# A change to a kernel

A Trainium2 kernel in raw Bass. Each change is traced through the code before it is run; then its result is given, and at the end why.

## The inputs

The reference program's inputs, by name, type and shape:

~~~text
x: float32 [128, 64, 128]
adj: float32 [64, 64]
L0_gnn_Wg0: float32 [128, 128]
L0_gnn_bg0: float32 [128]
L0_gnn_Wg1: float32 [128, 128]
L0_gnn_bg1: float32 [128]
L0_gnn_Wih: float32 [4, 512, 128]
L0_gnn_Whh: float32 [4, 512, 128]
L0_gnn_bih: float32 [4, 512]
L0_gnn_bhh: float32 [4, 512]
L0_ffn_router_w: float32 [32, 128]
L0_ffn_router_b: float32 [32]
L0_ffn_W1: float32 [32, 128, 32]
L0_ffn_b1: float32 [32, 32]
L0_ffn_W2: float32 [32, 32, 128]
L0_ffn_b2: float32 [32, 128]
L1_gnn_W1: float32 [128, 128]
L1_gnn_b1: float32 [128]
L1_gnn_W2: float32 [128, 128]
L1_gnn_b2: float32 [128]
L1_ffn_Wg: float32 [128, 8]
L1_ffn_bg: float32 [8]
L1_ffn_W1: float32 [8, 128, 512]
L1_ffn_b1: float32 [8, 512]
L1_ffn_W2: float32 [8, 512, 128]
L1_ffn_b2: float32 [8, 128]
~~~

## The kernel

This version passes the check below. Parts that the changes do not touch are left out, as marked.

~~~python
from contextlib import ExitStack
import concourse.bass as bass
from concourse import mybir
F32 = mybir.dt.float32
BF16 = mybir.dt.bfloat16
I32 = mybir.dt.int32
ALU = mybir.AluOpType
ACT = mybir.ActivationFunctionType
AX = mybir.AxisListType
P = 128
D = 128
NODES = 64
BATCH = 128
TOK = BATCH * NODES
TILE = 512
NT = TOK // TILE
GROUP = 4
SKIPS = 4
AFTER = 3
E0, H0 = 32, 32
C0 = E0 * H0 // P
E1, H1 = 8, 512
C1 = H1 // P
EPS = 1e-5
SHIFTS = 24
PASSES = 6
PASSES_LSTM = 4
LEAF = 16
SWEEPS = 7
BIG = 2.0 ** 100
class Chain:
    def __init__(self, engine, sem):
        self.engine, self.sem, self.n = engine, sem, 0
    def made(self, ins):
        self.n += 1
        ins.then_inc(self.sem, 1)
        return self.n
    def wait(self, n):
        self.engine.wait_ge(self.sem, n)
    def __call__(self, ins):
        self.wait(self.made(ins))
    def restart(self):
        self.engine.sem_clear(self.sem)
        self.n = 0
def build(nc, xT, adj, adjT, wg, bg0, bg1, wihT, whhT, bih, bhh, rwT, rb, f0w1, f0b1, f0w2, f0b2,
          g1w, g1b1, g1b2, wgate, bgate, f1w1, f1b1, f1w2, f1b2, outT):
    with ExitStack() as ctx:
        def sb(name, shape, dt=F32):
            return ctx.enter_context(nc.sbuf_tensor(name, shape, dt))
        def sem(name):
            return ctx.enter_context(nc.semaphore(name))
        X = sb("X", [P, TOK])
        Hh = sb("Hh", [P, TOK])
        WG = sb("WG", [P, 2, D])
        BG = sb("BG", [P, 2, D])
        WL = sb("WL", [P, 2, SKIPS, 4, D])
        WIH, WHH = WL[:, 0], WL[:, 1]
        BL = sb("BL", [P, 2, SKIPS, 4])
        RW = sb("RW", [P, E0])
        RB = sb("RB", [P, E0])
        W10 = sb("W10", [P, C0, P])
        B10 = sb("B10", [P, C0])
        W20 = sb("W20", [P, C0, D])
# ... lines 64 to 67 left out
        WGATE = sb("WGATE", [P, E1])
        BGATE = sb("BGATE", [P, E1])
        W11 = sb("W11", [P, E1, H1])
        B11 = sb("B11", [P, E1, C1])
        W21 = sb("W21", [P, E1, C1, D])
# ... lines 73 to 76 left out
        ident_b = sb("ident_b", [P, P], BF16)
        ones = sb("ones", [P, P])
        mean_w = sb("mean_w", [P, P])
        iota_e = sb("iota_e", [P, E0])
        iota_k = sb("iota_k", [NODES, SHIFTS])
        iota_p = sb("iota_p", [NODES, 1])
        eps_c = sb("eps_c", [P, 1])
        neg_sel = sb("neg_sel", [E0, C0, P], BF16)
        sel1 = sb("sel1", [3 * E1, E1, P], BF16)
        MIX_A = sb("MIX_A", [P, P])
        MIX_U = sb("MIX_U", [P, P])
        MIX_UT = sb("MIX_UT", [P, P])
        CX = sb("CX", [P, GROUP, TILE])
        SQ = sb("SQ", [P, GROUP, TILE])
        RS = sb("RS", [P, GROUP, TILE])
        NX = sb("NX", [P, GROUP, TILE])
        PS = ctx.enter_context(nc.psum_tensor("PS", [P, 8, TILE], F32))
        LG = sb("LG", [P, GROUP * 4, E0])
        EQ0 = sb("EQ0", [P, GROUP * 4, E0])
        ONE0 = sb("ONE0", [P, GROUP * 4, E0])
        M16 = sb("M16", [P, 6, GROUP * 4])
        OHT = RS[0:E0, :, :]
        NOT0 = WL[0:E0].rearrange("p a s g d -> p (a s g d)").bitcast(BF16)
        ONE1 = sb("ONE1", [P, 2, GROUP * 4, E1])
        WD = sb("WD", [P, 2, GROUP * 4, E1])
        GW3 = sb("GW3", [P, GROUP * 4, E1, 3], BF16)
        WT3 = sb("WT3", [3 * E1, GROUP, TILE], BF16)
        WB, PR = SQ[:, 0:2, :], SQ[:, 2:4, :]
        BLS = sb("BLS", [P, SKIPS, 4])
        GT = (CX, SQ)
        CC, TC, HS = RS[:, 0:2, :], RS[:, 2:4, :], NX[:, 0:2, :]
# ... lines 108 to 110 left out
        ADJ = sb("ADJ", [NODES, NODES])
        ADJT = sb("ADJT", [NODES, NODES])
        mix_zero = sem("mix_zero")
        WLOADS = [
# ... lines 115 to 122 left out
        N_LOADS = len(WLOADS) + 2
        AQ = sb("AQ", [NODES, 2 * NODES])
        COL = sb("COL", [NODES, 2])
        RHS = sb("RHS", [NODES, NODES + 1])
        ROWS = sb("ROWS", [NODES, NODES + 1])
        sc = sb("sc", [NODES, 24])
        VC = sb("VC", [NODES, 4])
        ROWT = sb("ROWT", [NODES, 3, NODES])
        NE2 = sb("NE2", [NODES, 2, NODES])
        TMP = sb("TMP", [NODES, 2, NODES])
        SCRATCH = sb("SCRATCH", [NODES, 15 * 3 * NODES])
        XB = SCRATCH[:, 0:NODES * SHIFTS].rearrange("p (i k) -> p i k", k=SHIFTS)
        LAM = sb("LAM", [NODES, SHIFTS])
        REC = sb("REC", [NODES, SHIFTS])
        ZZ = sb("ZZ", [NODES, 2, NODES])
        V6 = sb("V6", [NODES, 3, 2])
        AE = sb("AE", [NODES, 3])
        SC3 = sb("SC3", [NODES, 3, 3])
        lf = sb("lf", [NODES, 42, LEAF + 1])
        UU = sb("UU", [NODES, 2, NODES])
# ... lines 143 to 148 left out
        N_CONST = 1
        S = {}
        LN = "mean cent sq var sd rec norm "
        for st, names in (("g0", LN + "y1 y1s m1 g y2 y2s m2 out"),
                          ("f0", "res " + LN + "kept lg lgs small oh ohT nots flags hid act o fin relu room bank out"),
                          ("g1", LN + "y1 y1s m1 g y2 y2s m2 out"),
                          ("f1", LN + "lg lgs small gap sig w3 wT wTs hid act wb wbs o prod out")):
            for n in names.split():
                S[st, n] = sem(f"{st}_{n}")
        L = {(p, n): sem(f"lstm{p}_{n}") for p in range(1, SKIPS + 1) for n in ("gate", "act", "fc", "ig", "c", "tc", "h")}
        stored = sem("stored")
        block = ctx.enter_context(nc.Block())
        def tok(t, n=TILE):
            return bass.ds(t * TILE, n)
        def plan(p):
            windows = NODES // p
            batches = {1: 8, 2: 16, 3: 16, 4: 32}[p]
            return windows, batches, BATCH // batches // 2
        def window(p, tile, t):
            windows, batches, _ = plan(p)
            view = Hh[:, bass.ds(tile * (batches * NODES), batches * NODES)].rearrange("q (b n) -> q b n", n=NODES)
            return view[:, :, t:t + (windows - 1) * p + 1:p]
        def wide(x, p):
            windows, batches, _ = plan(p)
            return x[:, 0:windows * batches].rearrange("q (b w) -> q b w", w=windows)
        GATES = (0, 2, 1, 3)
        @block.sync
        def _(sp):
            sp.dma_start(ADJ[:, :], adj).then_inc(ld_adj, 16)
            sp.dma_start(ADJT[:, :], adjT).then_inc(ld_adj, 16)
            for k in range(4):
                sp.dma_start(X[:, k * TOK // 4:(k + 1) * TOK // 4], xT[:, k * TOK // 4:(k + 1) * TOK // 4])\
                  .then_inc(ld_x, 16)
            for dst, src in WLOADS:
                sp.dma_start(dst, src).then_inc(ld_w, 16)
            sp.wait_ge(mix_zero, 1)
            for r in range(2):
                blk = slice(r * NODES, (r + 1) * NODES)
                sp.dma_start(MIX_A[blk, blk], adjT).then_inc(ld_w, 16)
            sp.wait_ge(mixes_ready, 1)
            for m, (mix, u) in enumerate(((MIX_U, 0), (MIX_UT, 1))):
                for r in range(2):
                    blk = slice(r * NODES, (r + 1) * NODES)
                    sp.dma_start(mix[blk, blk], UU[:, u, :]).then_inc(mixes_ready, 16)
            with sp.Fori(0, NT) as t:
                sp.wait_ge(S["f1", "out"], t + 1)
                sp.dma_start(outT[:, tok(t)], X[:, tok(t)]).then_inc(stored, 16)
            sp.wait_ge(stored, 16 * NT)
        @block.gpsimd
        def _(pool):
# ... lines 199 to 208 left out
            g.memset(sel1[:, :, :], 1.0)
# ... lines 210 to 227 left out
            ch(g.affine_select(out=sel1[:, :, :], in_=sel1[:, :, :], compare_op=ALU.is_ge, fill=0.0, base=0,
                               pattern=[[-3, E1], [0, P]], channel_multiplier=1))
            ch(g.affine_select(out=sel1[:, :, :], in_=sel1[:, :, :], compare_op=ALU.is_gt, fill=0.0, base=3,
                               pattern=[[3, E1], [0, P]], channel_multiplier=-1))
            g.drain().then_inc(consts, 1)
            g.nop().then_inc(mix_zero, 1)
            for p in range(1, SKIPS + 1):
                windows, batches, pairs = plan(p)
# ... lines 236 to 257 left out
            with pool.Fori(0, NT // GROUP) as i:
                for u in range(GROUP):
                    pool.wait_ge(S["f0", "norm"], i * GROUP + u + 1)
                    g.tensor_copy(Hh[:, tok(i * GROUP + u)], NX[:, u, :]).then_inc(S["f0", "kept"], 1)
            g.nop().then_inc(S["f0", "room"], GROUP)
            with pool.Fori(0, NT // GROUP) as i:
                for u in range(GROUP):
                    t = i * GROUP + u
                    pool.wait_ge(S["f0", "relu"], i * GROUP + u + 1)
                    g.tensor_tensor(X[:, tok(t)], X[:, tok(t)], SQ[:, u, :], ALU.add).then_inc(S["f0", "room"], 1)
            pool.wait_ge(S["f0", "room"], GROUP + NT)
            g.nop().then_inc(S["f0", "out"], 1)
        @block.vector
        def _(dve):
            v = nc.vector
            ch = Chain(dve, eig_v)
            dve.wait_ge(consts, N_CONST)
            dve.wait_ge(ld_adj, 32)
            pe_n = [0]
            act_n = [0]
            def ask_pe(ins):
                pe_n[0] += 1
                ins.then_inc(eig_req, 1)
                dve.wait_ge(eig_pe, pe_n[0])
            def root_twice(ins, x, out, tmp):
                act_n[0] += 1
                ins.then_inc(eig_sq, 1)
                dve.wait_ge(eig_act, act_n[0])
                ch(v.reciprocal(tmp, out))
                ch(v.scalar_tensor_tensor(out, tmp, x, out, ALU.mult, ALU.add))
            def s(k):
                return sc[:, k:k + 1]
            def absolute(out, x):
                return v.scalar_tensor_tensor(out, x, -1.0, x, ALU.mult, ALU.max)
# ... lines 292 to 344 left out
            DR, ER, EP = ROWT[:, 0, :], ROWT[:, 1, :], ROWT[:, 2, :]
# ... lines 346 to 357 left out
            def lrow(k, a=0, b=LEAF):
                return lf[:, k, a:b]
            def one(k):
                return lf[:, k, 0:1]
# ... lines 362 to 497 left out
            def at(st, n, g, u=0, per=1):
                dve.wait_ge(S[st, n], g * (GROUP * per) + u + 1)
            def whole(st, n, g):
                dve.wait_ge(S[st, n], g * GROUP + GROUP)
            def centre(st, g):
                for u in range(GROUP):
                    at(st, "mean", g, u)
                    v.tensor_tensor(CX[:, u, :], X[:, tok(g * GROUP + u)], PS[:, u, :], ALU.subtract)\
                     .then_inc(S[st, "cent"], 1)
            def normalise(st, g):
                for u in range(GROUP):
                    at(st, "sd", g, u)
                    v.reciprocal(RS[:, u, :], RS[:, u, :]).then_inc(S[st, "rec"], 1)
                for u in range(GROUP):
                    at(st, "rec", g, u)
                    v.tensor_tensor(NX[:, u, :], CX[:, u, :], RS[:, u, :], ALU.mult).then_inc(S[st, "norm"], 1)
            def blocks(x):
                return x.rearrange("p (q d) -> p q d", q=TILE // P)
            def row_bias(row):
                return row.unsqueeze(1).to_broadcast([P, TILE // P, D])
# ... lines 518 to 528 left out
            def first_of(eq, one, width, peak, source, small):
                iota = iota_e[:, 0:width].unsqueeze(1).to_broadcast([P, GROUP * 4, width])
                def spread(x):
                    return x.unsqueeze(2).to_broadcast([P, GROUP * 4, width])
                small(v.tensor_reduce(M16[:, peak, :], source, AX.X, ALU.max))
                small(v.tensor_tensor(eq, source, spread(M16[:, peak, :]), ALU.is_ge))
                small(v.tensor_tensor(eq, eq, iota, ALU.mult))
                small(v.tensor_reduce(M16[:, 5, :], eq, AX.X, ALU.min))
                small(v.tensor_tensor(one, spread(M16[:, 5, :]), iota, ALU.is_equal))
# ... lines 538 to 558 left out
            CUTS = slice(LEAF - 1, 3 * LEAF, LEAF)
            BELOW = slice(LEAF, 3 * LEAF + 1, LEAF)
            def three(k, per=1):
                return SCRATCH[:, k * 3 * NODES:(k + per) * 3 * NODES].rearrange("p (m j) -> p m j", m=3)
            D3, E3, P3, NE3, QQ, RR = three(0), three(1), three(2), three(3, 2), three(5, 2), three(7, 2)
            GM, EQ, CD, CU, ZD, ZU = (three(k) for k in range(9, 15))
# ... lines 565 to 587 left out
            def ends(t, i):
                return t[:, :, i:2 * NODES - i:last - 2 * i]
# ... lines 590 to 627 left out
            def cut(c, torn, sign, live):
                ch(v.tensor_scalar(s(6), ER[:, c:c + 1], 0.0, 0.5, ALU.is_ge, ALU.subtract))
                ch(v.tensor_scalar(s(6), s(6), 2.0, None, ALU.mult))
                ch(v.scalar_tensor_tensor(s(7), ZD[:, 0, c + 1:c + 2], s(6), ZD[:, 0, c:c + 1], ALU.mult, ALU.add))
                ch(v.tensor_scalar(sign, s(7), 0.0, 0.5, ALU.is_lt, ALU.subtract))
                ch(absolute(ZU[:, 0, 0:2], ZD[:, torn, c:c + 2]))
                ch(v.tensor_reduce(s(7), ZU[:, 0, 0:2], AX.X, ALU.max))
                ch(v.tensor_tensor(s(7), s(7), ER[:, c:c + 1], ALU.mult))
                ch(absolute(s(7), s(7)))
                ch(v.tensor_tensor(live, s(7), s(18), ALU.is_gt))
# ... lines 638 to 644 left out
            def choose(out, a, b, flag):
                ch(v.tensor_tensor(s(2), a, b, ALU.subtract))
                ch(v.scalar_tensor_tensor(out, s(2), flag, b, ALU.mult, ALU.add))
# ... lines 648 to 658 left out
            with dve.Fori(0, NT // GROUP) as g:
                centre("g1", g)
                normalise("g1", g)
                for u in range(GROUP):
                    at("g1", "y1", g, u)
                    v.tensor_copy(SQ[:, u, :], PS[:, u, :]).then_inc(S["g1", "y1s"], 1)
                for u in range(GROUP):
                    at("g1", "y2", g, u)
                    v.tensor_tensor(blocks(SQ[:, u, :]), blocks(PS[:, u, :]), row_bias(G1B2[:, :]), ALU.add)\
                     .then_inc(S["g1", "y2s"], 1)
                for u in range(GROUP):
                    t = g * GROUP + u
                    at("g1", "m2", g, u)
                    v.tensor_tensor(X[:, tok(t)], X[:, tok(t)], PS[:, 4 + u, :], ALU.add).then_inc(S["g1", "out"], 1)
            dve.wait_ge(S["g1", "out"], NT)
            with dve.Fori(0, NT // GROUP) as g:
                dve.sem_clear(S["f1", "small"])
                centre("f1", g)
                normalise("f1", g)
                lg = LG[:, :, 0:E1]
                for u in range(GROUP):
                    at("f1", "lg", g, u)
                    v.tensor_tensor(lg[:, 4 * u:4 * u + 4, :], PS[:, u, 0:4 * E1].rearrange("p (q e) -> p q e", q=4),
                                    BGATE[:, :].unsqueeze(1).to_broadcast([P, 4, E1]), ALU.add)\
                     .then_inc(S["f1", "lgs"], 1)
                whole("f1", "lgs", g)
                small = Chain(dve, S["f1", "small"])
                one, two = ONE1[:, 0, :, :], ONE1[:, 1, :, :]
                first_of(EQ0[:, :, 0:E1], one, E1, 0, lg, small)
                small(v.scalar_tensor_tensor(lg, one, -3e38, lg, ALU.mult, ALU.add))
                first_of(EQ0[:, :, 0:E1], two, E1, 1, lg, small)
                v.tensor_tensor(M16[:, 2, :], M16[:, 0, :], M16[:, 1, :], ALU.subtract).then_inc(S["f1", "gap"], 1)
                dve.wait_ge(S["f1", "sig"], g * 2 + 2)
                for k in range(2):
                    small(v.tensor_tensor(WD[:, k, :, :], ONE1[:, k, :, :],
                                          M16[:, 3 + k, :].unsqueeze(2).to_broadcast([P, GROUP * 4, E1]), ALU.mult))
                wd, rest = WD[:, 0, :, :], WD[:, 1, :, :]
                small(v.tensor_tensor(wd, wd, rest, ALU.add))
                small(v.tensor_copy(GW3[:, :, :, 0], wd))
                small(v.tensor_tensor(rest, wd, GW3[:, :, :, 0], ALU.subtract))
                small(v.tensor_copy(GW3[:, :, :, 1], rest))
                small(v.tensor_tensor(rest, rest, GW3[:, :, :, 1], ALU.subtract))
                v.tensor_copy(GW3[:, :, :, 2], rest).then_inc(S["f1", "w3"], 1)
                for u in range(GROUP):
                    at("f1", "wT", g, u)
                    v.tensor_copy(WT3[:, u, :], PS[0:3 * E1, 4 + u, :]).then_inc(S["f1", "wTs"], 1)
                for u in range(GROUP):
                    t = g * GROUP + u
                    for e in range(E1):
                        k = u * E1 + e
                        at("f1", "o", g, k, E1)
                        at("f1", "wbs", g, k, E1)
                        v.scalar_tensor_tensor(PR[:, e % 2, :], PS[:, 6 + e % 2, :], B21[:, e:e + 1], WB[:, e % 2, :],
                                               ALU.add, ALU.mult).then_inc(S["f1", "prod"], 1)
                        at("f1", "prod", g, k, E1)
                        last = v.tensor_tensor(X[:, tok(t)], X[:, tok(t)], PR[:, e % 2, :], ALU.add)
                        if e == E1 - 1:
                            last.then_inc(S["f1", "out"], 1)
        @block.scalar
        def _(act):
            a = nc.scalar.activation
            for n in range(1 + NODES - 2):
                act.wait_ge(eig_sq, n + 1)
                x, out = (sc[:, 3:4], sc[:, 4:5]) if n == 0 else (sc[:, 8:9], sc[:, 9:10])
                a(out, x, ACT.Sqrt).then_inc(eig_act, 1)
            def at(st, n, g, u=0, per=1):
                act.wait_ge(S[st, n], g * (GROUP * per) + u + 1)
            def squares(st, g):
                for u in range(GROUP):
                    at(st, "cent", g, u)
                    a(SQ[:, u, :], CX[:, u, :], ACT.Square).then_inc(S[st, "sq"], 1)
            def deviations(st, g):
                for u in range(GROUP):
                    at(st, "var", g, u)
                    a(RS[:, u, :], PS[:, 4 + u, :], ACT.Sqrt, bias=eps_c[:, 0:1]).then_inc(S[st, "sd"], 1)
# ... lines 734 to 774 left out
            with act.Fori(0, NT // GROUP) as g:
# ... lines 776 to 778 left out
                for k in range(GROUP * C0 + AFTER):
# ... lines 780 to 785 left out
                    if k >= C0 + AFTER - 1 and (k - AFTER + 1) % C0 == 0:
# ... lines 787 to 790 left out
                        at("f0", "relu", g, u)
                        nc.scalar.nop().then_inc(S["f0", "bank"], 1)
            act.wait_ge(eig_sq, NODES)
            a(SC3[:, 1, :], SC3[:, 0, :], ACT.Sqrt).then_inc(eig_act, 1)
            with act.Fori(0, NT // GROUP) as g:
                squares("g1", g)
                deviations("g1", g)
                for u in range(GROUP):
                    at("g1", "m1", g, u)
                    a(RS[:, u, :], PS[:, 4 + u, :], ACT.Relu, bias=G1B1[:, 0:1]).then_inc(S["g1", "g"], 1)
            with act.Fori(0, NT // GROUP) as g:
                squares("f1", g)
                deviations("f1", g)
                act.wait_ge(S["f1", "gap"], g + 1)
                a(M16[:, 3, :], M16[:, 2, :], ACT.Sigmoid).then_inc(S["f1", "sig"], 1)
                a(M16[:, 4, :], M16[:, 2, :], ACT.Sigmoid, scale=-1.0).then_inc(S["f1", "sig"], 1)
                for k in range(GROUP * E1 * C1):
                    ke, e, c = k // C1, (k // C1) % E1, k % C1
                    if c == 0:
                        at("f1", "wb", g, ke, E1)
                        if ke >= 2:
                            at("f1", "prod", g, ke - 2, E1)
                        a(WB[:, e % 2, :], PS[:, 4 + e % 2, :], ACT.Copy).then_inc(S["f1", "wbs"], 1)
                    at("f1", "hid", g, k, E1 * C1)
                    if ke >= 1:
                        at("f1", "o", g, ke - 1, E1)
                    a(CX[:, k % 4, :], PS[:, k % 4, :], ACT.Gelu, bias=B11[:, e, c:c + 1]).then_inc(S["f1", "act"], 1)
        @block.tensor
        def _(pe):
# ... lines 820 to 823 left out
            def asked():
                requests[0] += 1
                pe.wait_ge(eig_req, requests[0])
            asked()
            mm(PS[0:NODES, 0, 0:NODES], ones[0:NODES, 0:NODES], TMP[:, 1, :], start=True, stop=True).then_inc(eig_pe, 1)
            for _ in range(NODES - 2):
                asked()
# ... lines 831 to 838 left out
            def at(st, n, g, u=0, per=1):
                pe.wait_ge(S[st, n], g * (GROUP * per) + u + 1)
            def moments(st, g):
                for u in range(GROUP):
                    mm(PS[:, u, :], mean_w[:, :], X[:, tok(g * GROUP + u)], start=True, stop=True)\
                        .then_inc(S[st, "mean"], 1)
                for u in range(GROUP):
                    at(st, "sq", g, u)
                    mm(PS[:, 4 + u, :], mean_w[:, :], SQ[:, u, :], start=True, stop=True).then_inc(S[st, "var"], 1)
            def by_tokens(st, g, src, ready, weight, bank, made):
                for u in range(GROUP):
                    at(st, ready, g, u)
                    for q in range(TILE // P):
                        last = mm(PS[:, bank + u, q * P:(q + 1) * P], src[:, u, q * P:(q + 1) * P], weight,
                                  start=True, stop=True)
                    last.then_inc(S[st, made], 1)
            def gnn(st, weights, mixes):
                with pe.Fori(0, NT // GROUP) as g:
                    moments(st, g)
                    by_tokens(st, g, NX, "norm", weights[:, 0, :], 0, "y1")
                    by_tokens(st, g, SQ, "y1s", mixes[0][:, :], 4, "m1")
                    by_tokens(st, g, RS, "g", weights[:, 1, :], 0, "y2")
                    by_tokens(st, g, SQ, "y2s", mixes[1][:, :], 4, "m2")
                    at(st, "out", g, GROUP - 1)
# ... lines 863 to 906 left out
            with pe.Fori(0, NT // GROUP) as g:
                LAG = 2
                for k in range(GROUP * C0 + LAG):
# ... lines 910 to 916 left out
                    if k >= LAG:
# ... lines 918 to 924 left out
                        if c == C0 - 1:
                            at("f0", "flags", g, u)
                            mm(PS[:, 4 + u, :], B20[:, :], OHT[:, u, :], start=False, stop=True)\
                                .then_inc(S["f0", "fin"], 1)
            pe.wait_ge(S["f0", "bank"], GROUP + NT)
            asked()
            mm(PS[0:NODES, 0, 0:NODES], VC[:, 0:1].broadcast_to(sq), I64, start=True, stop=True).then_inc(eig_pe, 1)
            asked()
            mm(PS[0:NODES, 0, 0:NODES], ZZ[:, 0, :], I64, start=True, stop=True).then_inc(eig_pe, 1)
            asked()
            mm(PS[0:NODES, 1, 0:NODES], QT, ZZ[:, 1, :], start=True, stop=True)
            mm(PS[0:NODES, 1, NODES:2 * NODES], ZZ[:, 1, :], QT, start=True, stop=True).then_inc(eig_pe, 1)
            pe.wait_ge(S["f0", "out"], 1)
            pe.wait_ge(mixes_ready, 1 + 4 * 16)
            gnn("g1", G1W, (MIX_U, MIX_UT))
            with pe.Fori(0, NT // GROUP) as g:
                moments("f1", g)
                for u in range(GROUP):
                    at("f1", "norm", g, u)
                    for q in range(TILE // P):
                        last = mm(PS[:, u, q * E1:(q + 1) * E1], NX[:, u, q * P:(q + 1) * P], WGATE[:, :],
                                  start=True, stop=True)
                    last.then_inc(S["f1", "lg"], 1)
                pe.wait_ge(S["f1", "w3"], g + 1)
                for u in range(GROUP):
                    for q in range(TILE // P):
                        last = mm(PS[0:3 * E1, 4 + u, q * P:(q + 1) * P],
                                  GW3[:, 4 * u + q, :, :].rearrange("p e k -> p (e k)"), ident_b[:, :],
                                  start=True, stop=True)
                    last.then_inc(S["f1", "wT"], 1)
                pe.wait_ge(S["f1", "wTs"], g * GROUP + GROUP)
                LAG = 3
                for k in range(GROUP * E1 * C1 + LAG):
                    if k < GROUP * E1 * C1:
                        ke, u, e, c = k // C1, k // C1 // E1, (k // C1) % E1, k % C1
                        if c == 0:
                            if ke >= 2:
                                at("f1", "wbs", g, ke - 2, E1)
                            mm(PS[:, 4 + e % 2, :], sel1[:, e, :], WT3[:, u, :], start=True, stop=True)\
                                .then_inc(S["f1", "wb"], 1)
                        if k >= 4:
                            at("f1", "act", g, k - 4, E1 * C1)
                        mm(PS[:, k % 4, :], W11[:, e, c * P:(c + 1) * P], NX[:, u, :], start=True, stop=True)\
                            .then_inc(S["f1", "hid"], 1)
                    if k >= LAG:
                        j = k - LAG
                        ke, u, e, c = j // C1, j // C1 // E1, (j // C1) % E1, j % C1
                        if c == 0 and ke >= 2:
                            at("f1", "prod", g, ke - 2, E1)
                        at("f1", "act", g, j, E1 * C1)
                        last = mm(PS[:, 6 + e % 2, :], W21[:, e, c, :], CX[:, j % 4, :], start=(c == 0), stop=(c == C1 - 1))
                        if c == C1 - 1:
                            last.then_inc(S["f1", "o"], 1)
                at("f1", "out", g, GROUP - 1)
def kernel(x, adj, L0_gnn_Wg0, L0_gnn_bg0, L0_gnn_Wg1, L0_gnn_bg1, L0_gnn_Wih, L0_gnn_Whh, L0_gnn_bih, L0_gnn_bhh,
           L0_ffn_router_w, L0_ffn_router_b, L0_ffn_W1, L0_ffn_b1, L0_ffn_W2, L0_ffn_b2, L1_gnn_W1, L1_gnn_b1,
           L1_gnn_W2, L1_gnn_b2, L1_ffn_Wg, L1_ffn_bg, L1_ffn_W1, L1_ffn_b1, L1_ffn_W2, L1_ffn_b2):
    import numpy as np
    import concourse.bacc as bacc
    from concourse.bass_utils import run_bass_kernel_spmd
    def n(a):
        return np.asarray(a)
    def lstm_w(w):
        return n(w).transpose(2, 0, 1).reshape(D, SKIPS, 4, D)
    def lstm_b(b):
        return n(b).reshape(SKIPS, 4, D).transpose(2, 0, 1)
    arrays = dict(
        xT=n(x).reshape(TOK, D).T, adj=n(adj), adjT=n(adj).T,
        wg=np.stack([n(L0_gnn_Wg0), n(L0_gnn_Wg1)], axis=1), bg0=n(L0_gnn_bg0), bg1=n(L0_gnn_bg1),
        wihT=lstm_w(L0_gnn_Wih), whhT=lstm_w(L0_gnn_Whh), bih=lstm_b(L0_gnn_bih), bhh=lstm_b(L0_gnn_bhh),
        rwT=n(L0_ffn_router_w).T, rb=n(L0_ffn_router_b),
        f0w1=n(L0_ffn_W1).transpose(1, 0, 2).reshape(D, C0, P),
        f0b1=n(L0_ffn_b1).reshape(C0, P).T,
        f0w2=n(L0_ffn_W2).reshape(C0, P, D).transpose(1, 0, 2), f0b2=n(L0_ffn_b2),
        g1w=np.stack([n(L1_gnn_W1), n(L1_gnn_W2)], axis=1), g1b1=n(L1_gnn_b1).reshape(D, 1), g1b2=n(L1_gnn_b2),
        wgate=n(L1_ffn_Wg), bgate=n(L1_ffn_bg),
        f1w1=n(L1_ffn_W1).transpose(1, 0, 2), f1b1=n(L1_ffn_b1).reshape(E1, C1, P).transpose(2, 0, 1),
        f1w2=n(L1_ffn_W2).reshape(E1, C1, P, D).transpose(2, 0, 1, 3), f1b2=n(L1_ffn_b2).T,
    )
    arrays = {k: np.ascontiguousarray(a) for k, a in arrays.items()}
    nc = bacc.Bacc("TRN2", target_bir_lowering=False, num_devices=1)
    args = [nc.dram_tensor(k, a.shape, mybir.dt.from_np(a.dtype), kind="ExternalInput").ap()
            for k, a in arrays.items()]
    args.append(nc.dram_tensor("outT", (D, TOK), F32, kind="ExternalOutput").ap())
    build(nc, *args)
    r = run_bass_kernel_spmd(nc, [arrays], core_ids=[0])
    return np.ascontiguousarray(r.results[0]["outT"].T).reshape(BATCH, NODES, D)
~~~

## The check

Each version is built for the chip and then run in the instruction-level simulator with its race detector on. The run must end, and the outputs must be finite and agree with the reference within bounds. A version can fail by a data race, a semaphore race, a deadlock, NaN or inf, wrong values, a read of memory that it has not written, or a refusal by the build. The simulator fills memory that was never written with NaN and refuses most reads of bytes that still belong to an earlier tile.

## Change 1, to the kernel above

~~~diff
--- before.py
+++ after.py
@@ -3,6 +3,7 @@
 from concourse import mybir
 F32 = mybir.dt.float32
 BF16 = mybir.dt.bfloat16
+F32R = mybir.dt.float32r
 I32 = mybir.dt.int32
 ALU = mybir.AluOpType
 ACT = mybir.ActivationFunctionType
@@ -14,6 +15,8 @@
 TOK = BATCH * NODES
 TILE = 512
 NT = TOK // TILE
+RING = 4
+LAG = 3
 GROUP = 4
 SKIPS = 4
 AFTER = 3
@@ -50,26 +53,31 @@
         def sem(name):
             return ctx.enter_context(nc.semaphore(name))
         X = sb("X", [P, TOK])
-        Hh = sb("Hh", [P, TOK])
+        with ExitStack() as first:
+            Hh, WL, W11, W21, W10, W20 = (first.enter_context(nc.sbuf_tensor(name, shape, F32)) for name, shape in (
+                ("Hh", [P, TOK]),
+                ("WL", [P, 2, SKIPS, 4, D]),
+                ("W11", [P, E1, H1]), ("W21", [P, E1, C1, D]),
+                ("W10", [P, C0, P]), ("W20", [P, C0, D])))
+        W11H, W21H = sb("W11H", [P, E1, H1], F32R), sb("W21H", [P, E1, C1, D], F32R)
+        W11L = sb("W11L", [P, E1, H1], F32R)
+        NXH, NXL = sb("NXH", [P, GROUP, TILE], F32R), sb("NXL", [P, GROUP, TILE], F32R)
+        HIDH, HIDL = sb("HIDH", [P, RING, TILE], F32R), sb("HIDL", [P, RING, TILE], F32R)
+        W21L = sb("W21L", [P, E1, C1, D], F32R)
         WG = sb("WG", [P, 2, D])
         BG = sb("BG", [P, 2, D])
-        WL = sb("WL", [P, 2, SKIPS, 4, D])
         WIH, WHH = WL[:, 0], WL[:, 1]
         BL = sb("BL", [P, 2, SKIPS, 4])
         RW = sb("RW", [P, E0])
         RB = sb("RB", [P, E0])
-        W10 = sb("W10", [P, C0, P])
         B10 = sb("B10", [P, C0])
-        W20 = sb("W20", [P, C0, D])
         B20 = sb("B20", [E0, D])
         G1W = sb("G1W", [P, 2, D])
         G1B1 = sb("G1B1", [P, 1])
         G1B2 = sb("G1B2", [P, D])
         WGATE = sb("WGATE", [P, E1])
         BGATE = sb("BGATE", [P, E1])
-        W11 = sb("W11", [P, E1, H1])
         B11 = sb("B11", [P, E1, C1])
-        W21 = sb("W21", [P, E1, C1, D])
         B21 = sb("B21", [P, E1])
         ident = sb("ident", [P, P])
         anti = sb("above", [NODES, NODES])
@@ -82,7 +90,7 @@
         iota_p = sb("iota_p", [NODES, 1])
         eps_c = sb("eps_c", [P, 1])
         neg_sel = sb("neg_sel", [E0, C0, P], BF16)
-        sel1 = sb("sel1", [3 * E1, E1, P], BF16)
+        sel1 = sb("sel1", [P, GROUP, E1, P], BF16)
         MIX_A = sb("MIX_A", [P, P])
         MIX_U = sb("MIX_U", [P, P])
         MIX_UT = sb("MIX_UT", [P, P])
@@ -97,10 +105,10 @@
         M16 = sb("M16", [P, 6, GROUP * 4])
         OHT = RS[0:E0, :, :]
         NOT0 = WL[0:E0].rearrange("p a s g d -> p (a s g d)").bitcast(BF16)
-        ONE1 = sb("ONE1", [P, 2, GROUP * 4, E1])
-        WD = sb("WD", [P, 2, GROUP * 4, E1])
-        GW3 = sb("GW3", [P, GROUP * 4, E1, 3], BF16)
-        WT3 = sb("WT3", [3 * E1, GROUP, TILE], BF16)
+        ONE1, WD = (ONE0[:, 8 * k:8 * k + 8, :].rearrange("p b e -> p (b e)")
+                    .rearrange("p (k b e) -> p k b e", k=2, b=GROUP * 4) for k in range(2))
+        GW3 = sb("GW3", [P, TILE // P, GROUP, 32], BF16)
+        WT3 = sb("WT3", [P, TILE], BF16)
         WB, PR = SQ[:, 0:2, :], SQ[:, 2:4, :]
         BLS = sb("BLS", [P, SKIPS, 4])
         GT = (CX, SQ)
@@ -152,7 +160,7 @@
         for st, names in (("g0", LN + "y1 y1s m1 g y2 y2s m2 out"),
                           ("f0", "res " + LN + "kept lg lgs small oh ohT nots flags hid act o fin relu room bank out"),
                           ("g1", LN + "y1 y1s m1 g y2 y2s m2 out"),
-                          ("f1", LN + "lg lgs small gap sig w3 wT wTs hid act wb wbs o prod out")):
+                          ("f1", LN + "vars lg lgs small gap sig w3 wT wTs nxh nxl split hid act low used wb wbs prod out")):
             for n in names.split():
                 S[st, n] = sem(f"{st}_{n}")
         L = {(p, n): sem(f"lstm{p}_{n}") for p in range(1, SKIPS + 1) for n in ("gate", "act", "fc", "ig", "c", "tc", "h")}
@@ -206,7 +214,8 @@
             g.memset(mean_w[:, :], 1.0 / D)
             g.memset(eps_c[:, :], EPS)
             g.memset(neg_sel[:, :, :], -BIG)
-            g.memset(sel1[:, :, :], 1.0)
+            g.memset(sel1[:, :, :, :], 1.0)
+            g.memset(GW3[:, :, :, :], 0.0)
             g.iota(iota_e[:, :], [[1, E0]], base=-64, channel_multiplier=0, allow_small_or_imprecise_dtypes=True)
             g.iota(iota_k[:, :], [[1, SHIFTS]], base=1, channel_multiplier=0, allow_small_or_imprecise_dtypes=True)
             g.iota(iota_p[:, :], [[1, 1]], base=0, channel_multiplier=1, allow_small_or_imprecise_dtypes=True)
@@ -225,10 +234,11 @@
                                pattern=[[P, C0], [1, P]], channel_multiplier=-H0))
             ch(g.affine_select(out=neg_sel[:, :, :], in_=neg_sel[:, :, :], compare_op=ALU.is_gt, fill=0.0, base=H0,
                                pattern=[[-P, C0], [-1, P]], channel_multiplier=H0))
-            ch(g.affine_select(out=sel1[:, :, :], in_=sel1[:, :, :], compare_op=ALU.is_ge, fill=0.0, base=0,
-                               pattern=[[-3, E1], [0, P]], channel_multiplier=1))
-            ch(g.affine_select(out=sel1[:, :, :], in_=sel1[:, :, :], compare_op=ALU.is_gt, fill=0.0, base=3,
-                               pattern=[[3, E1], [0, P]], channel_multiplier=-1))
+            for u in range(GROUP):
+                ch(g.affine_select(out=sel1[:, u, :, :], in_=sel1[:, u, :, :], compare_op=ALU.is_ge, fill=0.0,
+                                   base=-32 * u, pattern=[[-3, E1], [0, P]], channel_multiplier=1))
+                ch(g.affine_select(out=sel1[:, u, :, :], in_=sel1[:, u, :, :], compare_op=ALU.is_gt, fill=0.0,
+                                   base=32 * u + 3, pattern=[[3, E1], [0, P]], channel_multiplier=-1))
             g.drain().then_inc(consts, 1)
             g.nop().then_inc(mix_zero, 1)
             for p in range(1, SKIPS + 1):
@@ -267,6 +277,11 @@
                     g.tensor_tensor(X[:, tok(t)], X[:, tok(t)], SQ[:, u, :], ALU.add).then_inc(S["f0", "room"], 1)
             pool.wait_ge(S["f0", "room"], GROUP + NT)
             g.nop().then_inc(S["f0", "out"], 1)
+            for k, (w, high, low) in enumerate(((W11[:, :, :], W11H[:, :, :], W11L[:, :, :]),
+                                                (W21[:, :, :, :], W21H[:, :, :, :], W21L[:, :, :, :]))):
+                g.tensor_copy(high, w).then_inc(S["f1", "split"], 1)
+                pool.wait_ge(S["f1", "split"], 2 * k + 1)
+                g.tensor_tensor(low, w, high.bitcast(F32), ALU.subtract).then_inc(S["f1", "split"], 1)
         @block.vector
         def _(dve):
             v = nc.vector
@@ -670,50 +685,106 @@
                     t = g * GROUP + u
                     at("g1", "m2", g, u)
                     v.tensor_tensor(X[:, tok(t)], X[:, tok(t)], PS[:, 4 + u, :], ALU.add).then_inc(S["g1", "out"], 1)
-            dve.wait_ge(S["g1", "out"], NT)
-            with dve.Fori(0, NT // GROUP) as g:
-                dve.sem_clear(S["f1", "small"])
-                centre("f1", g)
-                normalise("f1", g)
-                lg = LG[:, :, 0:E1]
-                for u in range(GROUP):
-                    at("f1", "lg", g, u)
-                    v.tensor_tensor(lg[:, 4 * u:4 * u + 4, :], PS[:, u, 0:4 * E1].rearrange("p (q e) -> p q e", q=4),
-                                    BGATE[:, :].unsqueeze(1).to_broadcast([P, 4, E1]), ALU.add)\
-                     .then_inc(S["f1", "lgs"], 1)
-                whole("f1", "lgs", g)
-                small = Chain(dve, S["f1", "small"])
-                one, two = ONE1[:, 0, :, :], ONE1[:, 1, :, :]
-                first_of(EQ0[:, :, 0:E1], one, E1, 0, lg, small)
-                small(v.scalar_tensor_tensor(lg, one, -3e38, lg, ALU.mult, ALU.add))
-                first_of(EQ0[:, :, 0:E1], two, E1, 1, lg, small)
-                v.tensor_tensor(M16[:, 2, :], M16[:, 0, :], M16[:, 1, :], ALU.subtract).then_inc(S["f1", "gap"], 1)
-                dve.wait_ge(S["f1", "sig"], g * 2 + 2)
-                for k in range(2):
-                    small(v.tensor_tensor(WD[:, k, :, :], ONE1[:, k, :, :],
-                                          M16[:, 3 + k, :].unsqueeze(2).to_broadcast([P, GROUP * 4, E1]), ALU.mult))
-                wd, rest = WD[:, 0, :, :], WD[:, 1, :, :]
-                small(v.tensor_tensor(wd, wd, rest, ALU.add))
-                small(v.tensor_copy(GW3[:, :, :, 0], wd))
-                small(v.tensor_tensor(rest, wd, GW3[:, :, :, 0], ALU.subtract))
-                small(v.tensor_copy(GW3[:, :, :, 1], rest))
-                small(v.tensor_tensor(rest, rest, GW3[:, :, :, 1], ALU.subtract))
-                v.tensor_copy(GW3[:, :, :, 2], rest).then_inc(S["f1", "w3"], 1)
-                for u in range(GROUP):
-                    at("f1", "wT", g, u)
-                    v.tensor_copy(WT3[:, u, :], PS[0:3 * E1, 4 + u, :]).then_inc(S["f1", "wTs"], 1)
-                for u in range(GROUP):
-                    t = g * GROUP + u
-                    for e in range(E1):
-                        k = u * E1 + e
-                        at("f1", "o", g, k, E1)
-                        at("f1", "wbs", g, k, E1)
+            lg = LG[:, :, 0:E1]
+            one, two = ONE1[:, 0, :, :], ONE1[:, 1, :, :]
+            wd, rest = WD[:, 0, :, :], WD[:, 1, :, :]
+            eq, peaks = EQ0[:, :, 0:E1], M16
+            iota = iota_e[:, 0:E1].unsqueeze(1).to_broadcast([P, GROUP * 4, E1])
+            def spread(x):
+                return x.unsqueeze(2).to_broadcast([P, GROUP * 4, E1])
+            def by_tile(x):
+                return x.rearrange("p (u q) e -> p u q e", u=GROUP)
+            def part(k):
+                return GW3[:, :, :, k:3 * E1:3].rearrange("p q u e -> p u q e")
+            GATE = (
+                lambda: v.tensor_tensor(lg, PS[:, 3, 0:GROUP * 4 * E1].rearrange("p (q e) -> p q e", e=E1),
+                                        BGATE[:, :].unsqueeze(1).to_broadcast([P, GROUP * 4, E1]), ALU.add),
+                lambda: v.tensor_reduce(peaks[:, 0, :], lg, AX.X, ALU.max),
+                lambda: v.tensor_tensor(eq, lg, spread(peaks[:, 0, :]), ALU.is_ge),
+                lambda: v.tensor_tensor(eq, eq, iota, ALU.mult),
+                lambda: v.tensor_reduce(peaks[:, 5, :], eq, AX.X, ALU.min),
+                lambda: v.tensor_tensor(one, spread(peaks[:, 5, :]), iota, ALU.is_equal),
+                lambda: v.scalar_tensor_tensor(lg, one, -3e38, lg, ALU.mult, ALU.add),
+                lambda: v.tensor_reduce(peaks[:, 1, :], lg, AX.X, ALU.max),
+                lambda: v.tensor_tensor(eq, lg, spread(peaks[:, 1, :]), ALU.is_ge),
+                lambda: v.tensor_tensor(eq, eq, iota, ALU.mult),
+                lambda: v.tensor_reduce(peaks[:, 5, :], eq, AX.X, ALU.min),
+                lambda: v.tensor_tensor(two, spread(peaks[:, 5, :]), iota, ALU.is_equal),
+            )
+            WEIGHTS = (
+                lambda: v.tensor_scalar(peaks[:, 3, :], peaks[:, 4, :], 0.5, 0.5, ALU.mult, ALU.add),
+                lambda: v.tensor_scalar(peaks[:, 4, :], peaks[:, 4, :], -0.5, 0.5, ALU.mult, ALU.add),
+                lambda: v.tensor_tensor(wd, one, spread(peaks[:, 3, :]), ALU.mult),
+                lambda: v.tensor_tensor(rest, two, spread(peaks[:, 4, :]), ALU.mult),
+                lambda: v.tensor_tensor(wd, wd, rest, ALU.add),
+                lambda: v.tensor_copy(part(0), by_tile(wd)),
+                lambda: v.tensor_tensor(by_tile(rest), by_tile(wd), part(0), ALU.subtract),
+                lambda: v.tensor_copy(part(1), by_tile(rest)),
+                lambda: v.tensor_tensor(by_tile(rest), by_tile(rest), part(1), ALU.subtract),
+            )
+            small = Chain(dve, S["f1", "small"])
+            def prepare(k, n):
+                if k == 0:
+                    small.restart()
+                for u in range(GROUP):
+                    if k == 8 * u + 2:
+                        at("f1", "mean", n, u)
+                        v.tensor_tensor(CX[:, u, :], X[:, tok(n * GROUP + u)], PS[:, 3, :], ALU.subtract)\
+                         .then_inc(S["f1", "cent"], 1)
+                    if k == 40 + 3 * u:
+                        at("f1", "sd", n, u)
+                        v.reciprocal(RS[:, u, :], RS[:, u, :]).then_inc(S["f1", "rec"], 1)
+                    if k == 41 + 3 * u:
+                        at("f1", "rec", n, u)
+                        v.tensor_tensor(CX[:, u, :], CX[:, u, :], RS[:, u, :], ALU.mult).then_inc(S["f1", "norm"], 1)
+                    if k == (100, 104, 108, 129)[u]:
+                        at("f1", "nxh", n, u)
+                        v.tensor_tensor(NXL[:, u, :], CX[:, u, :], NXH[:, u, :].bitcast(F32), ALU.subtract)\
+                         .then_inc(S["f1", "nxl"], 1)
+                if k == 56:
+                    dve.wait_ge(S["f1", "lg"], n + 1)
+                if 56 <= k < 56 + len(GATE):
+                    small(GATE[k - 56]())
+                if k == 69:
+                    v.tensor_tensor(peaks[:, 2, :], peaks[:, 0, :], peaks[:, 1, :], ALU.subtract)\
+                     .then_inc(S["f1", "gap"], 1)
+                if k == 76:
+                    dve.wait_ge(S["f1", "sig"], n + 1)
+                if 76 <= k < 76 + len(WEIGHTS):
+                    small(WEIGHTS[k - 76]())
+                if k == 86:
+                    v.tensor_copy(part(2), by_tile(rest)).then_inc(S["f1", "w3"], 1)
+                if k == 128:
+                    dve.wait_ge(S["f1", "wT"], n + 1)
+                    v.tensor_copy(WT3[:, :], PS[:, 3, :]).then_inc(S["f1", "wTs"], 1)
+            CHUNKS = GROUP * E1 * C1
+            def main(g, n):
+                for k in range(CHUNKS + LAG):
+                    if k < CHUNKS:
+                        at("f1", "act", g, k, E1 * C1)
+                        v.tensor_tensor(HIDL[:, k % RING, :], NX[:, k % RING, :], HIDH[:, k % RING, :].bitcast(F32),
+                                        ALU.subtract).then_inc(S["f1", "low"], 1)
+                    ke = (k - LAG) // C1
+                    if k >= LAG and (k - LAG) % C1 == C1 - 1:
+                        u, e = ke // E1, ke % E1
+                        at("f1", "used", g, ke * C1 + C1 - 1, E1 * C1)
+                        at("f1", "wbs", g, ke, E1)
                         v.scalar_tensor_tensor(PR[:, e % 2, :], PS[:, 6 + e % 2, :], B21[:, e:e + 1], WB[:, e % 2, :],
                                                ALU.add, ALU.mult).then_inc(S["f1", "prod"], 1)
-                        at("f1", "prod", g, k, E1)
-                        last = v.tensor_tensor(X[:, tok(t)], X[:, tok(t)], PR[:, e % 2, :], ALU.add)
+                        at("f1", "prod", g, ke + 2, E1)
+                        last = v.tensor_tensor(X[:, tok(g * GROUP + u)], X[:, tok(g * GROUP + u)], PR[:, e % 2, :], ALU.add)
                         if e == E1 - 1:
                             last.then_inc(S["f1", "out"], 1)
+                    if n is not None:
+                        prepare(k, n)
+            dve.wait_ge(S["g1", "out"], NT)
+            dve.wait_ge(S["f1", "split"], 4)
+            v.nop().then_inc(S["f1", "prod"], 2)
+            for k in range(CHUNKS + 2):
+                prepare(k, 0)
+            with dve.Fori(0, NT // GROUP - 1) as g:
+                main(g, g + 1)
+            main(NT // GROUP - 1, None)
         @block.scalar
         def _(act):
             a = nc.scalar.activation
@@ -798,23 +869,45 @@
                 for u in range(GROUP):
                     at("g1", "m1", g, u)
                     a(RS[:, u, :], PS[:, 4 + u, :], ACT.Relu, bias=G1B1[:, 0:1]).then_inc(S["g1", "g"], 1)
-            with act.Fori(0, NT // GROUP) as g:
-                squares("f1", g)
-                deviations("f1", g)
-                act.wait_ge(S["f1", "gap"], g + 1)
-                a(M16[:, 3, :], M16[:, 2, :], ACT.Sigmoid).then_inc(S["f1", "sig"], 1)
-                a(M16[:, 4, :], M16[:, 2, :], ACT.Sigmoid, scale=-1.0).then_inc(S["f1", "sig"], 1)
-                for k in range(GROUP * E1 * C1):
-                    ke, e, c = k // C1, (k // C1) % E1, k % C1
-                    if c == 0:
-                        at("f1", "wb", g, ke, E1)
-                        if ke >= 2:
-                            at("f1", "prod", g, ke - 2, E1)
-                        a(WB[:, e % 2, :], PS[:, 4 + e % 2, :], ACT.Copy).then_inc(S["f1", "wbs"], 1)
-                    at("f1", "hid", g, k, E1 * C1)
-                    if ke >= 1:
-                        at("f1", "o", g, ke - 1, E1)
-                    a(CX[:, k % 4, :], PS[:, k % 4, :], ACT.Gelu, bias=B11[:, e, c:c + 1]).then_inc(S["f1", "act"], 1)
+            CHUNKS = GROUP * E1 * C1
+            def prepare(k, n):
+                for u in range(GROUP):
+                    if k == 8 * u + 8:
+                        at("f1", "var", n, u)
+                        a(RS[:, u, :], PS[:, 3, :], ACT.Copy).then_inc(S["f1", "vars"], 1)
+                    if k == 8 * u + 4:
+                        at("f1", "cent", n, u)
+                        a(RS[:, u, :], CX[:, u, :], ACT.Square).then_inc(S["f1", "sq"], 1)
+                    if k == 36:
+                        at("f1", "vars", n, u)
+                        a(RS[:, u, :], RS[:, u, :], ACT.Sqrt, bias=eps_c[:, 0:1]).then_inc(S["f1", "sd"], 1)
+                    if k == (98, 102, 106, 128)[u]:
+                        at("f1", "norm", n, u)
+                        a(NXH[:, u, :], CX[:, u, :], ACT.Copy).then_inc(S["f1", "nxh"], 1)
+                if k == 72:
+                    act.wait_ge(S["f1", "gap"], n + 1)
+                    a(M16[:, 4, :], M16[:, 2, :], ACT.Tanh, scale=0.5).then_inc(S["f1", "sig"], 1)
+            def main(g, n):
+                for k in range(CHUNKS + 1):
+                    if k < CHUNKS:
+                        ke, e, c = k // C1, (k // C1) % E1, k % C1
+                        if c == 0:
+                            at("f1", "wb", g, ke, E1)
+                            at("f1", "prod", g, ke, E1)
+                            a(WB[:, e % 2, :], PS[:, 4 + e % 2, :], ACT.Copy).then_inc(S["f1", "wbs"], 1)
+                        at("f1", "hid", g, k, E1 * C1)
+                        if k >= RING:
+                            at("f1", "used", g, k - RING, E1 * C1)
+                        a(HIDH[:, k % RING, :], PS[:, k % 3, :], ACT.Gelu, bias=B11[:, e, c:c + 1])
+                        a(NX[:, k % RING, :], PS[:, k % 3, :], ACT.Gelu, bias=B11[:, e, c:c + 1]).then_inc(S["f1", "act"], 1)
+                    if n is not None:
+                        prepare(k, n)
+            act.wait_ge(S["f1", "split"], 4)
+            for k in range(CHUNKS + 1):
+                prepare(k, 0)
+            with act.Fori(0, NT // GROUP - 1) as g:
+                main(g, g + 1)
+            main(NT // GROUP - 1, None)
         @block.tensor
         def _(pe):
             mm = nc.tensor.matmul
@@ -937,45 +1030,69 @@
             pe.wait_ge(S["f0", "out"], 1)
             pe.wait_ge(mixes_ready, 1 + 4 * 16)
             gnn("g1", G1W, (MIX_U, MIX_UT))
-            with pe.Fori(0, NT // GROUP) as g:
-                moments("f1", g)
-                for u in range(GROUP):
-                    at("f1", "norm", g, u)
-                    for q in range(TILE // P):
-                        last = mm(PS[:, u, q * E1:(q + 1) * E1], NX[:, u, q * P:(q + 1) * P], WGATE[:, :],
+            CHUNKS = GROUP * E1 * C1
+            def product(out, wh, wl, xh, xl, start, stop):
+                mm(out, wh, xh, start=start, stop=False)
+                mm(out, wl, xh, start=False, stop=False)
+                return mm(out, wh, xl, start=False, stop=stop)
+            def prepare(k, n):
+                for u in range(GROUP):
+                    if k == 8 * u + 8 and u + 1 < GROUP or k == 0 and u == GROUP - 1:
+                        m = (u + 1) % GROUP
+                        if m:
+                            at("f1", "vars", n, m - 1)
+                        mm(PS[:, 3, :], mean_w[:, :], X[:, tok(n * GROUP + m)], start=True, stop=True)\
+                            .then_inc(S["f1", "mean"], 1)
+                    if k == 8 * u + 6:
+                        at("f1", "sq", n, u)
+                        mm(PS[:, 3, :], mean_w[:, :], RS[:, u, :], start=True, stop=True).then_inc(S["f1", "var"], 1)
+                if k == 54:
+                    at("f1", "norm", n, GROUP - 1)
+                    for b in range(GROUP * 4):
+                        last = mm(PS[:, 3, b * E1:(b + 1) * E1], CX[:, b // 4, (b % 4) * P:(b % 4 + 1) * P], WGATE[:, :],
                                   start=True, stop=True)
                     last.then_inc(S["f1", "lg"], 1)
-                pe.wait_ge(S["f1", "w3"], g + 1)
-                for u in range(GROUP):
+                if k == CHUNKS - 1:
+                    pe.wait_ge(S["f1", "w3"], n + 1)
                     for q in range(TILE // P):
-                        last = mm(PS[0:3 * E1, 4 + u, q * P:(q + 1) * P],
-                                  GW3[:, 4 * u + q, :, :].rearrange("p e k -> p (e k)"), ident_b[:, :],
+                        last = mm(PS[:, 3, q * P:(q + 1) * P], GW3[:, q, :, :].rearrange("p u k -> p (u k)"), ident_b[:, :],
                                   start=True, stop=True)
                     last.then_inc(S["f1", "wT"], 1)
-                pe.wait_ge(S["f1", "wTs"], g * GROUP + GROUP)
-                LAG = 3
-                for k in range(GROUP * E1 * C1 + LAG):
-                    if k < GROUP * E1 * C1:
+            def main(g, n):
+                for k in range(CHUNKS + LAG):
+                    if k < CHUNKS:
                         ke, u, e, c = k // C1, k // C1 // E1, (k // C1) % E1, k % C1
+                        if k == 0:
+                            pe.wait_ge(S["f1", "wTs"], g + 1)
                         if c == 0:
                             if ke >= 2:
                                 at("f1", "wbs", g, ke - 2, E1)
-                            mm(PS[:, 4 + e % 2, :], sel1[:, e, :], WT3[:, u, :], start=True, stop=True)\
+                            mm(PS[:, 4 + e % 2, :], sel1[:, u, e, :], WT3[:, :], start=True, stop=True)\
                                 .then_inc(S["f1", "wb"], 1)
-                        if k >= 4:
-                            at("f1", "act", g, k - 4, E1 * C1)
-                        mm(PS[:, k % 4, :], W11[:, e, c * P:(c + 1) * P], NX[:, u, :], start=True, stop=True)\
-                            .then_inc(S["f1", "hid"], 1)
+                        if k % (E1 * C1) == 0:
+                            at("f1", "nxl", g, u)
+                        if k >= 3:
+                            at("f1", "act", g, k - 3, E1 * C1)
+                        cols = slice(c * P, (c + 1) * P)
+                        product(PS[:, k % 3, :], W11H[:, e, cols], W11L[:, e, cols], NXH[:, u, :], NXL[:, u, :],
+                                True, True).then_inc(S["f1", "hid"], 1)
                     if k >= LAG:
                         j = k - LAG
-                        ke, u, e, c = j // C1, j // C1 // E1, (j // C1) % E1, j % C1
-                        if c == 0 and ke >= 2:
-                            at("f1", "prod", g, ke - 2, E1)
-                        at("f1", "act", g, j, E1 * C1)
-                        last = mm(PS[:, 6 + e % 2, :], W21[:, e, c, :], CX[:, j % 4, :], start=(c == 0), stop=(c == C1 - 1))
-                        if c == C1 - 1:
-                            last.then_inc(S["f1", "o"], 1)
-                at("f1", "out", g, GROUP - 1)
+                        ke, e, c = j // C1, (j // C1) % E1, j % C1
+                        if c == 0:
+                            at("f1", "prod", g, ke, E1)
+                        at("f1", "low", g, j, E1 * C1)
+                        last = product(PS[:, 6 + e % 2, :], W21H[:, e, c, :], W21L[:, e, c, :],
+                                       HIDH[:, j % RING, :], HIDL[:, j % RING, :], c == 0, c == C1 - 1)
+                        last.then_inc(S["f1", "used"], 1)
+                    if n is not None:
+                        prepare(k, n)
+            pe.wait_ge(S["f1", "split"], 4)
+            for k in range(CHUNKS):
+                prepare(k, 0)
+            with pe.Fori(0, NT // GROUP - 1) as g:
+                main(g, g + 1)
+            main(NT // GROUP - 1, None)
 def kernel(x, adj, L0_gnn_Wg0, L0_gnn_bg0, L0_gnn_Wg1, L0_gnn_bg1, L0_gnn_Wih, L0_gnn_Whh, L0_gnn_bih, L0_gnn_bhh,
            L0_ffn_router_w, L0_ffn_router_b, L0_ffn_W1, L0_ffn_b1, L0_ffn_W2, L0_ffn_b2, L1_gnn_W1, L1_gnn_b1,
            L1_gnn_W2, L1_gnn_b2, L1_ffn_Wg, L1_ffn_bg, L1_ffn_W1, L1_ffn_b1, L1_ffn_W2, L1_ffn_b2):
~~~

### Trace

1. Hunks in order.
- F32R, RING=4 and LAG=3 become module names.
- Hh, WL, W11, W21, W10, W20 move into an inner stack that closes. W11H, W21H, W11L, NXH, NXL, HIDH, HIDL, W21L follow it.
- sel1 grows to [P,4,8,128]. ONE1 and WD become views of ONE0. GW3 is [P,4,4,32] and WT3 is [P,512].
- f1 gains vars, nxh, nxl, split, low, used and loses o.
- Pool zeroes GW3, builds sel1 per u, and splits the weights after f0.
- In f1, DVE, ACT and PE use `prepare(k, n)` for the next group inside `main(g, n)`. Preparation uses bank 3, hidden chunks banks 0-2, gates 4-5, outputs 6-7.

2. Overlay, in KiB after X. Old: Hh 0-32, WL 32-48, W11 48-64, W21 64-80, W10 80-84, W20 84-88. New: W11H 0-16, W21H 16-32, W11L 32-48, NXH 48-56, NXL 56-64, HIDH 64-72, HIDL 72-80, W21L 80-96. Does a split output land on a split input? Outputs cover Hh, WL, W10, W20 and fresh bytes; inputs are W11 and W21. They are disjoint. NXH, NXL, HIDH and HIDL do cover the inputs, but ACT and DVE start f1 with `wait_ge(S["f1", "split"], 4)`.

3. Can Pool overwrite Hh, WL, W10 or W20 while f0 reads them? Pool waits `room` at GROUP + NT, each room add follows `relu`, and that follows `fin`, the last PE product of the tile. Matmuls complete in program order, so earlier reads are finished. The `ld_w` waits are in left-out lines; f0 cannot reach this point without its weights.

4. Split counts: copy, wait 1, subtract, copy, wait 3, subtract. Three requires all three earlier increments, so no other set meets it. Each Pool core reads its own partitions.

5. Space. The printed total comes near the limit, so bytes are added.
- X plus overlay: 131072. WG through B21: about 4740.
- Constants ident through MIX_UT, with sel1 8192 and neg_sel 2048: about 14300.
- CX, SQ, RS, NX: 32768. LG, EQ0, ONE0, M16, GW3, WT3, BLS: 8640.
- ADJ through UU, SCRATCH 11520 and lf 2856 included: about 19120.
- Sum about 210640 against about 208 KiB.
Left-out declarations could use the remaining about 2.2 KB, so this cannot be closed. Net growth is 8192+6144-2048+256-3072 = 9472 bytes.

6. Gate layout. Logit block b = 4u+q reads CX[:, b//4, (b%4)*P...] and writes columns 8b. `part(k)` stores token block q, tile u, expert e at column 3e+k. The flattened stationary is 32u+3e+k, 128 wide. sel1 keeps p >= 32u+3e and p < 32u+3e+3. These agree, and columns 24-31 are zero from the memset. tanh(x/2)*0.5+0.5 is the sigmoid, and the -0.5 form is its complement. ONE1 uses ONE0 rows 0-7 and WD 8-15: 256 elements each, disjoint.

7. Bank 3. At k=0 PE writes mean 0; DVE reads at 2 (`cent`); ACT squares at 4; PE writes var at 6 after `sq`; ACT copies out at 8 (`vars`); PE writes mean 1 at 8 after `vars`. u=3: mean 24, cent 26, square 28, var 30, copy 32. Logits at 54 wait for norm 3, which follows every `vars`. wT at 127 waits `w3`, after DVE read the logits. Next main's k=0 waits `wTs` >= g+1 before mean 0. No two engines meet in the bank.

8. Which LAG does PE use? The removed lines included `LAG = 3` in f1, yet f0 in the same PE function still has `LAG = 2`. That makes LAG local to the PE body, so nested `main` reads 2, not the module's 3. PE therefore runs k = 0..129 with j = k-2. Does it break anything? All 128 chunks are still covered, and preparation ends at 127. At k=2 PE waits `low` 1, from DVE k=0, needing `act` 1 from ACT, needing `hid` 1 from PE k=0. Here `low` at j=0 is value 1. At k=129 it waits for chunk 127, whose hid was issued at k=127. DVE at k waits `used` for chunk k-3, which PE supplies at k-1. Only distance is lost; no wait depends on the two values matching.

9. `prod` offset. The nop gives 2. ACT and PE wait 32g+ke+1, so completed products >= 32g+ke-1, meaning ke-2 is done. ke=0, g=0: 1 <= 2 passes. g=1, ke=0: 31 completed, so products 0..30 are done and slot 0 is free. DVE waits 32g+ke+3, its own product. Product ke-2 is issued by DVE at k=4ke-2, before either consumer blocks it.

10. Hidden ring. ACT k writes HIDH and NX slot k%4 after `used` k-4; `used` follows `low` k-4, so NX was read too. PE bank k%3 waits `act` k-3. At a new group k<4 has no `used` wait, but `hid` 0 was issued after product 127 and PE finishes in order. NX was read, since PE waited `low` 127. Banks 4 and 5: `wbs` 30 and 31 precede `act` 124..127 on FIFO ACT, which PE covered. DVE writes HIDL after `act`, hence after `used`.

11. NXH rewrite. ACT at 98, 102, 106 has waited `hid` for those chunks; tiles 0, 1, 2 end at chunks 31, 63, 95. Tile 3 waits until 128, after `hid` 127. NXL follows at 100, 104, 108, 129 through `nxh`. The prologues run 130 on DVE, 129 on ACT and 128 on PE, covering 129, 128 and 127. PE waits `nxl` before each tile.

12. CX, RS, M16, WT3. DVE writes CX of the next group after waiting every `nxh` and `lg`. RS square follows `cent`, past the old norm read. WT3 is overwritten at DVE k=128 after `wT`, which PE issues after its last sel1 read at k=124. SQ now serves only WB and PR. `small.restart()` clears after every increment was waited.

13. Waits across engines: PE 54 needs DVE 50, DVE 56 needs PE 54, ACT 72 needs DVE 69, DVE 76 needs ACT 72, PE 127 needs DVE 86, DVE 128 needs PE 127, DVE 129 needs ACT 128. Each looks backward or to a part already issued; no cycle.

14. Operands. Both matmul operands are F32R and output goes to fp32 PSUM; Pool touches SBUF only. First product starts (in banks 6-7 only at c = 0), the other two accumulate, for each bank alone; high*high + low*high + high*low loses only low*low. The Trainium skill says little more about float32r in matmul.

15. Weighing. No race, cycle or wrong index follows from the printed lines. The riskiest new access is the reuse of W11 and W21 bytes by NXH and HIDH, closed by `split` >= 4. The shadowed LAG should cost only time. Residual risk is the space margin and float32r rules of the builder. The forecast is a pass.

Verdict before the run: it passes the check (chance of passing: 77 in 100).

### Result

The version passed the check.

## Why change 1 passed

A near version deadlocked:

~~~text
DeadlockException: Deadlock detected!
simulate(): machine quiescent with 7 timeline(s) still parked — deadlock:
  Core 0: DVE waits for ACT, ACT waits for DVE.
  The program has branches, so an instruction said to be still to come may never run.
  Core 0: DVE is stuck at I-6656 (TensorTensor, kernel.py:765): f1_act (Sem190) is 8 and must be >= 9. ACT I-8933 (Activation, kernel.py:902) adds 1 on each pass of its loop, and ACT is stuck in that loop at I-8990; 255 more instructions would add to it.
[cut]
~~~

From that version to this one:

~~~diff
--- before.py
+++ after.py
@@ -760,11 +760,11 @@
             CHUNKS = GROUP * E1 * C1
             def main(g, n):
-                for k in range(CHUNKS + LAG + 2):
+                for k in range(CHUNKS + LAG):
                     if k < CHUNKS:
                         at("f1", "act", g, k, E1 * C1)
                         v.tensor_tensor(HIDL[:, k % RING, :], NX[:, k % RING, :], HIDH[:, k % RING, :].bitcast(F32),
                                         ALU.subtract).then_inc(S["f1", "low"], 1)
-                    ke = (k - LAG - 1) // C1 - 1
-                    if ke >= 0 and (k - LAG - 1) % C1 == 0:
+                    ke = (k - LAG) // C1
+                    if k >= LAG and (k - LAG) % C1 == C1 - 1:
                         u, e = ke // E1, ke % E1
                         at("f1", "used", g, ke * C1 + C1 - 1, E1 * C1)
~~~

The easiest place to break is the order of DVE's waits against ACT's.
- At the first chunk of each expert, ACT runs `at("f1", "prod", g, ke, E1)`. For chunk 8 in group 0, ke = 2, so it needs `prod` >= 3. The nop supplies 2, so product 0 must be finished.
- At its own k, DVE first waits for `act` k + 1. Product 0 must therefore be issued at some k below 8.
- Here `ke = (k - LAG) // C1` and `(k - LAG) % C1 == C1 - 1` place product ke at k = 4ke + 6. Product 0 comes at k = 6, after `act` 7. Its `used` >= 4 comes from PE's trip k = 5.

In the near version, `(k - LAG - 1) % C1 == 0` with `ke = (k - LAG - 1) // C1 - 1` gives k = 4ke + 8. Product 0 then stood behind DVE's wait for `act` >= 9, and ACT could add the ninth only after product 0.

The message shows this: `f1_act` is 8 and must be >= 9, with DVE at the TensorTensor I-6656. It says DVE and ACT wait for each other. ACT's semaphore at I-8990 is cut off, but between its eighth and ninth `act` the only printed wait on a DVE increment is the one for `f1_prod`. The rule comes from the code: a wait stalls everything behind it on that engine.

On a chip. No chip run of this version is shown, and a pass in the simulator leaves that open.

The trace in hindsight. The forecast was right. Step 9 decided it: product ke-2 is issued "by DVE at k=4ke-2", two trips before ACT asks for it at 4ke. Its words leave DVE's own `act` wait at that trip implicit, yet the count is the one that separates this version from the near one. Step 8's shadowed LAG recounts correctly: PE uses 2, and `used` for chunk k-3 comes at PE's k-1. The result settles the space doubt of step 5 and the builder's acceptance of float32r in steps 14 and 15. Step 3 rested partly on left-out lines for `relu`, `fin` and `ld_w`, and step 5 on unseen declarations.

To carry over. When a software-pipelined loop delays a consumer on one engine, compute the trip at which it is issued, list the waits ahead of it in that same trip, and check that none needs an increment whose producer waits for this consumer.
